# A change to a kernel

A Trainium2 kernel in raw Bass. Each change is traced through the code before it is run; then its result is given, and at the end why.

## The reference

~~~python
import numpy as np
import jax
import jax.numpy as jnp
def _softmax(x, axis=-1):
    return jax.nn.softmax(x, axis=axis)
def _gelu(x):
    return jax.nn.gelu(x, approximate=True)
def _silu(x):
    return jax.nn.silu(x)
def _sigmoid(x):
    return jax.nn.sigmoid(x)
def _layernorm(x, axis=-1, eps=1e-05):
    m = jnp.mean(x, axis=axis, keepdims=True)
    v = jnp.var(x, axis=axis, keepdims=True)
    return (x - m) / jnp.sqrt(v + eps)
def _scatter_add(tgt, idx, src, axis=0):
    return tgt.at[idx].add(src)
def _segment_sum(src, seg, n):
    return jax.ops.segment_sum(src, seg, n)
kernel_name = 'mk_seq_postln_d1_jaxref_r4_cc93b3'
def setup_inputs(seed: int=0):
    np.random.seed(seed)
    _w = jnp.asarray
    def _L0_attn_setup():
        import jax, jax.numpy as jnp
        import numpy as np
        FILTER_ORDER = 64
        def _pos_embedding(seq_len, dim):
            position = jnp.arange(seq_len, dtype=jnp.float32)[:, None]
            div_term = jnp.exp(jnp.arange(0, dim, 2, dtype=jnp.float32) * (-jnp.log(10000.0) / dim))
            ang = position * div_term
            pe = jnp.zeros((seq_len, dim), dtype=jnp.float32)
            pe = pe.at[:, 0::2].set(jnp.sin(ang))
            pe = pe.at[:, 1::2].set(jnp.cos(ang))
            return pe
        key = jax.random.key(seed)
        k1, k2, k3 = jax.random.split(key, 3)
        B, L, D = (4, 1024, 256)
        x = jax.random.normal(k1, (B, L, D), dtype=jnp.float32)
        W1 = jax.random.normal(k2, (FILTER_ORDER, D), dtype=jnp.float32) * (1.0 / np.sqrt(FILTER_ORDER))
        b1 = jnp.zeros((D,), dtype=jnp.float32)
        W2 = jax.random.normal(k3, (D, D), dtype=jnp.float32) * (1.0 / np.sqrt(D))
        b2 = jnp.zeros((D,), dtype=jnp.float32)
        return {'x': x, 'W1': W1, 'b1': b1, 'W2': W2, 'b2': b2}
    _L0_attn_in = _L0_attn_setup()
    def _L0_ffn_setup():
        import jax, jax.numpy as jnp
        import numpy as np
        NUM_EXPERTS = 8
        TOP_K = 2
        CAPACITY_FACTOR = 1.25
        key = jax.random.key(seed)
        ks = jax.random.split(key, 5)
        B, S, D, H, E = (4, 512, 256, 512, NUM_EXPERTS)
        scale = 0.02
        return {'x': jax.random.normal(ks[0], (B, S, D), dtype=jnp.float32), 'gate_w': jax.random.normal(ks[1], (E, D), dtype=jnp.float32) * scale, 'gate_proj_w': jax.random.normal(ks[2], (E, H, D), dtype=jnp.float32) * scale, 'up_proj_w': jax.random.normal(ks[3], (E, H, D), dtype=jnp.float32) * scale, 'down_proj_w': jax.random.normal(ks[4], (E, D, H), dtype=jnp.float32) * scale}
    _L0_ffn_in = _L0_ffn_setup()
    _d = {'L0_attn_x': _L0_attn_in['x'], 'L0_attn_W1': _L0_attn_in['W1'], 'L0_attn_b1': _L0_attn_in['b1'], 'L0_attn_W2': _L0_attn_in['W2'], 'L0_attn_b2': _L0_attn_in['b2'], 'L0_ffn_gate_w': _L0_ffn_in['gate_w'], 'L0_ffn_gate_proj_w': _L0_ffn_in['gate_proj_w'], 'L0_ffn_up_proj_w': _L0_ffn_in['up_proj_w'], 'L0_ffn_down_proj_w': _L0_ffn_in['down_proj_w']}
    _x0 = _d['L0_attn_x']
    _d['L0_attn_x'] = jax.random.normal(jax.random.fold_in(jax.random.key(seed), 1), (2, 2048, 256), dtype=_x0.dtype)
    del _x0
    return _d
def reference(L0_attn_x, L0_attn_W1, L0_attn_b1, L0_attn_W2, L0_attn_b2, L0_ffn_gate_w, L0_ffn_gate_proj_w, L0_ffn_up_proj_w, L0_ffn_down_proj_w):
    def _L0_attn_ref(x, W1, b1, W2, b2):
        import jax, jax.numpy as jnp
        import numpy as np
        FILTER_ORDER = 64
        def _pos_embedding(seq_len, dim):
            position = jnp.arange(seq_len, dtype=jnp.float32)[:, None]
            div_term = jnp.exp(jnp.arange(0, dim, 2, dtype=jnp.float32) * (-jnp.log(10000.0) / dim))
            ang = position * div_term
            pe = jnp.zeros((seq_len, dim), dtype=jnp.float32)
            pe = pe.at[:, 0::2].set(jnp.sin(ang))
            pe = pe.at[:, 1::2].set(jnp.cos(ang))
            return pe
        B, L, D = x.shape
        pos_emb = _pos_embedding(L, FILTER_ORDER)
        h = jax.nn.gelu(pos_emb @ W1 + b1, approximate=False)
        filt = h @ W2 + b2
        n = 2 * L
        x_fft = jnp.fft.rfft(x, n=n, axis=1)
        f_fft = jnp.fft.rfft(filt[None, :, :], n=n, axis=1)
        out = jnp.fft.irfft(x_fft * f_fft, n=n, axis=1)[:, :L, :]
        return out
    def _L0_ffn_ref(x, gate_w, gate_proj_w, up_proj_w, down_proj_w):
        import jax, jax.numpy as jnp
        import numpy as np
        NUM_EXPERTS = 8
        TOP_K = 2
        CAPACITY_FACTOR = 1.25
        B, S, D = x.shape
        E, K = (NUM_EXPERTS, TOP_K)
        T = B * S
        xf = x.reshape(T, D)
        logits = xf @ gate_w.T
        probs = jax.nn.softmax(logits, axis=-1)
        top_p, top_i = jax.lax.top_k(probs, K)
        w = top_p / (jnp.sum(top_p, axis=-1, keepdims=True) + 1e-09)
        capacity = int(CAPACITY_FACTOR * T / E)
        oh = jax.nn.one_hot(top_i, E, dtype=jnp.int32)
        rank = jnp.cumsum(oh, axis=0) - 1
        my_rank = jnp.sum(rank * oh, axis=-1)
        keep = (my_rank < capacity).astype(w.dtype)
        comb = jnp.einsum('tk,tke->te', w * keep, oh.astype(w.dtype))
        out = jnp.zeros_like(xf)
        for e in range(E):
            g = jax.nn.silu(xf @ gate_proj_w[e].T)
            u = xf @ up_proj_w[e].T
            y = g * u @ down_proj_w[e].T
            out = out + comb[:, e:e + 1] * y
        return out.reshape(B, S, D)
    x = L0_attn_x
    x = _layernorm(x + _L0_attn_ref(x, L0_attn_W1, L0_attn_b1, L0_attn_W2, L0_attn_b2), axis=-1)
    x = _layernorm(x + _L0_ffn_ref(x, L0_ffn_gate_w, L0_ffn_gate_proj_w, L0_ffn_up_proj_w, L0_ffn_down_proj_w), axis=-1)
    return x
_drawn_inputs = setup_inputs
def setup_inputs(seed=0):
    import zlib
    import numpy as np
    out = dict(_drawn_inputs(seed))
    spreads = {'L0_attn_b1': (0.0, 0.1), 'L0_attn_b2': (0.0, 0.1)}
    factors = {'L0_ffn_gate_w': 4.017,
     'L0_ffn_gate_proj_w': 3.601,
     'L0_ffn_up_proj_w': 3.581,
     'L0_ffn_down_proj_w': 3.575}
    for name, (base, spread) in spreads.items():
        noise = np.random.default_rng([zlib.crc32(name.encode()), seed]).standard_normal(out[name].shape)
        drawn = base * np.exp(spread * noise) if base else spread * noise
        out[name] = jnp.asarray(drawn.astype(out[name].dtype))
    for name, factor in factors.items():
        out[name] = (out[name] * factor).astype(out[name].dtype)
    return out
~~~

## The kernel

This version passes the check below. Parts that the changes do not touch are left out, as marked.

~~~python
from contextlib import ExitStack
import numpy as np
import concourse.bass as bass
from concourse import mybir
P = 128
B, L, D = 2, 2048, 256
T = B * L
NI = T // P
NB = NI // B
FO = 64
N1, N2 = L // P, P
GD = P // N1
LG = 8
LOADS = D // GD // LG
FILLS = D // GD // 2
CH = 32
NCH = D // CH
E, H, K = 8, 512, 2
CAP = int(1.25 * T / E)
RT = CAP // P
HALF = CAP // 2
ROWS = E * CAP
YS = 8
ZR = 4
DC, HC = D // P, H // P
WPART = DC * H
# ... lines 27 to 30 left out
F16 = mybir.dt.float16
# ... lines 32 to 34 left out
X = mybir.AxisListType.X
def constants():
# ... lines 37 to 48 left out
    across = np.zeros((GD, N1, N1, 2, GD))
    for d in range(GD):
        across[d, :, :, 0, d] = np.cos(th)
# ... lines 52 to 67 stand in the diff
            back[q, :, 0, h, :, q, h] = np.cos(th).T
            back[q, :, 1, h, :, q, h] = -np.sin(th).T
    c["back"] = back.reshape(P, 2 * P).astype(f)
    c["ident"] = np.eye(P, dtype=f)
    c["below"] = np.triu(np.ones((P, P)), 1).astype(f)
    rows = np.zeros((P, K * E * NB + E + E))
    mask = np.ones((K * E, NB))
    mask[:, 0] = 0
    rows[:, 0:K * E * NB] = mask.reshape(-1)
    rows[:, K * E * NB:K * E * NB + E] = np.arange(E) * CAP - 1
# ... lines 78 to 84 stand in the diff
    ctx = ExitStack()
    with ctx:
        def sem(name):
            return ctx.enter_context(nc.semaphore(name))
        def sb(stack, name, shape, dt=F32):
            return stack.enter_context(nc.sbuf_tensor(name, shape, dt))
        xn = sb(ctx, "xn", [P, NI, D])
        c_ident = sb(ctx, "c_ident", [P, P])
        c_below = sb(ctx, "c_below", [P, P])
        c_rows = sb(ctx, "c_rows", [P, K * E * NB + 2 * E])
        c_ones = sb(ctx, "c_ones", [P, P])
        c_gate = sb(ctx, "c_gate", [P, DC, E])
        stats = sb(ctx, "stats", [P, NI, 6])
        lnt = sb(ctx, "lnt", [P, 8, NI])
        w_top = sb(ctx, "w_top", [P, K, NI])
        idx_put = sb(ctx, "idx_put", [P, K, NI], U32)
        idx_get = sb(ctx, "idx_get", [P, K, NI], U32)
        conv = ExitStack()
# ... lines 103 to 111 stand in the diff
        zt = [sb(conv, f"zt{s}", [P, CH * 32]) for s in range(2)]
        w1 = sb(conv, "w1", [FO, D])
# ... lines 114 to 120 stand in the diff
        scan = sb(conv, "scan", [P, K, E, NB])
        rk = sb(conv, "rk", [P, K, E, NB])
# ... lines 123 to 129 stand in the diff
        hT = early[:, 0:DC * L].rearrange("p (c l) -> p c l", c=DC)
        pos = early[0:FO, DC * L:DC * L + L]
        conv.close()
# ... lines 133 to 149 left out
        ps = ctx.enter_context(nc.psum_tensor("ps", [P, 8, 512], F32))
        in_filter, in_across, in_back, in_const = (sem(n) for n in ("in_filter", "in_across", "in_back", "in_const"))
        in_ring = [sem(f"in_ring{s}") for s in range(2)]
        in_mats = [sem(f"in_mats{s}") for s in range(4)]
        fil_stored = [sem(f"fil_stored{c}") for c in range(DC)]
        zero_stored = sem("zero_stored")
        put_done = [sem(f"put_done{k}") for k in range(K)]
        in_xg = [sem(f"in_xg{s}") for s in range(2)]
        in_w = [sem(f"in_w{s}") for s in range(2)]
        y_stored = [sem(f"y_stored{s}") for s in range(2)]
# ... lines 160 to 170 stand in the diff
        xt_full, xth_done, xtl_done = sem("xt_full"), sem("xth_done"), sem("xtl_done")
        wh_done, wl_done = sem("wh_done"), sem("wl_done")
# ... lines 173 to 181 stand in the diff
        xg_v = [t.rearrange("(n j p) d -> n p j d", j=RT, p=P) for t in xg_dram]
# ... lines 183 to 188 stand in the diff
            for dst, src in ((w1[:, :], W1), (bias[:, 0, :], b1), (pos[:, :], posT), (w2[:, :, :], W2), (bias[:, 1, :], b2)):
                sp.dma_start(dst, src).then_inc(in_filter, 16)
            sp.dma_start(c_across[:, :], across).then_inc(in_across, 16)
# ... lines 192 to 204 stand in the diff
                    load_ring(1, l2, s, src_f)
# ... lines 206 to 212 stand in the diff
            for s in range(2):
                load_ring(2, 0, s, src_x[1])
            with sp.Fori(1, N1 // 4) as k4:
                for s in range(4):
                    sp.wait_ge(z_full, 4 * k4 + s - 3)
# ... lines 218 to 275 left out
        def _(pool):
# ... lines 277 to 293 left out
            for k in range(K):
                for s in range(2):
                    pool.wait_ge(y_stored[s], 16 * (E // 2) * (k + 1) + 16)
                for i in range(NI):
                    pool.wait_ge(yg_used, k * NI + i + 1)
                    nc.gpsimd.indirect_dma_start(
                        yg[i % YS][:, :], None, y_dram[k][:, :],
# ... lines 301 to 307 stand in the diff
            act.sem_inc(fhat_done, 2)
            act.sem_inc(fin_done, 2 * YS)
            for s in range(2):
                act.sem_inc(y_stored[s], 16)
# ... lines 312 to 322 left out
                    act.wait_ge(tap_done, n // 4 + 1)
                    act.dma_start(fil_dram[(n // 4) * P:(n // 4 + 1) * P, :], fT[:, n // 4, :]).then_inc(fil_stored[n // 4], 16)
# ... lines 325 to 337 stand in the diff
                nc.scalar.activation(zv[:, bass.ds(2 * k, 2), :], ps[:, 4 + s, :].rearrange("p (r c) -> p r c", r=2),
                                     ACT.Copy).then_inc(z_done, 1)
            def keep_back(b):
                with act.Fori(0, NCH // 2) as c2:
                    for s in range(2):
                        act.wait_ge(back_full, NCH * b + 2 * c2 + s + 1)
                        nc.scalar.activation(xn[:, b * NB:(b + 1) * NB, bass.ds((2 * c2 + s) * CH, CH)],
                                             ps[:, 6 + s, :].rearrange("p (d i) -> p i d", i=NB), ACT.Copy).then_inc(back_kept, 1)
            def keep_turned(b):
# ... lines 347 to 365 stand in the diff
                act.wait_ge(fil_stored[c], 16)
            keep_x1(1, x1f)
            with act.Fori(0, N1 // 2) as k2:
                for s in range(2):
                    k = 2 * k2 + s
                    act.wait_ge(fwd_full, k + 1)
                    nc.scalar.activation(fhat[:, bass.ds(k, 1), :, :].rearrange("p a r d -> p (a r d)"), ps[:, s, :],
                                         ACT.Copy).then_inc(fhat_done, 1)
            with act.Fori(0, N1 // 2) as k2:
# ... lines 375 to 394 stand in the diff
                nc.scalar.activation(
                    xth[s][:, :, 2 * j * P:(2 * j + w) * P].rearrange("p c (t r) -> p t c r", t=w),
                    ps[:, 4 + j % 2, 0:w * D].rearrange("p (t c r) -> p t c r", t=w, c=DC), ACT.Copy).then_inc(xth_done, 1)
# ... lines 398 to 443 left out
                keep_y(2 * E - 1, 1, t)
            with act.Fori(0, NI // YS // 2) as g2:
# ... lines 446 to 453 stand in the diff
                                             bias=lnt[:, 7, u * YS + j:u * YS + j + 1],
                                             scale=lnt[:, 6, u * YS + j:u * YS + j + 1]).then_inc(fin_done, 1)
        @block.tensor
        def _(pe):
            pe.sem_inc(x1_full, 8)
            pe.sem_inc(xt_full, 2 * XT_PER)
            mm = nc.tensor.matmul
# ... lines 461 to 466 left out
            for n in range(DC * 4):
                pe.wait_ge(h_done, DC * 4)
                if n >= 4:
                    pe.wait_ge(f_done, n - 3)
                for c in range(DC):
# ... lines 472 to 479 stand in the diff
                            pe.wait_ge(x1_done, FILLS * m + 8 * l2 + 4 * s + j + 1)
                            for g in range(2):
                                last = mm(ps[:, j, g * 256:(g + 1) * 256], ring[s][:, 2 * j + g, :], c_across[:, :],
# ... lines 483 to 496 stand in the diff
            def inverse(b, k, s, ms):
# ... lines 498 to 508 stand in the diff
                        pe.wait_ge(zt_done, NCH * b + 2 * c2 + s + 1)
                        pe.wait_ge(back_kept, NCH * b + 2 * c2 + s + 1)
                        zs = zt[s].rearrange("p (d h i) -> p h d i", h=2, i=NB)
                        for h in range(2):
                            last = mm(ps[:, 6 + s, :], c_back[:, h, :], zs[:, h], start=(h == 0), stop=(h == 1))
# ... lines 514 to 542 stand in the diff
            go_across(1)
            pe.wait_ge(x1_done, 4 + 2 * FILLS)
            with pe.Fori(0, N1 // 4) as k4:
                for s in range(4):
                    pe.wait_ge(fhat_done, 4 * k4 + s + 1)
                    forward(0, 4 * k4 + s, x1f, s % 2, s)
            pe.wait_ge(fhat_done, 2 + N1)
            pe.wait_ge(in_back, 16)
# ... lines 551 to 575 stand in the diff
            def turn(n, s, j):
                if j == 0:
# ... lines 578 to 580 left out
                for t in range(2 * j, min(2 * j + 2, RT)):
                    for c in range(DC):
                        o = (t % 2) * D + c * P
                        last = nc.tensor.transpose(ps[:, 4 + j % 2, o:o + P], xg[s][:, t, c * P:(c + 1) * P], c_ident[:, :])
# ... lines 585 to 591 left out
            def down(n, e, s, t):
# ... lines 593 to 596 left out
                for c in range(HC):
                    off = 2 * WPART + c * D
                    last = split_mm(ps[:, 6 + (RT * s + t) % 2, 0:D], ah[s][:, c, t * P:(t + 1) * P], al[s][:, c, t * P:(t + 1) * P],
                                    wslice(wh, e, off, D), wslice(wl, e, off, D), c == 0, c == HC - 1)
                last.then_inc(y_full, 1)
            def expert(n, e, s, turn_next=True, last_rows=True, last_e=None):
                pe.wait_ge(xtl_done, XT_PER * (n + 1))
                pe.wait_ge(wl_done, 2 + 3 * e + 2)
                for j in range(Q_PER):
                    pe.wait_ge(a_done, Q_PER * n + j + 1)
                    r = slice((j % 2) * HALF, (j % 2 + 1) * HALF)
                    for part in range(2):
                        for c in range(DC):
                            off = part * WPART + c * H + (j // 2) * P
                            last = split_mm(ps[:, 2 * (j % 2) + part, 0:HALF], wslice(wh, e, off, P), wslice(wl, e, off, P),
# ... lines 612 to 632 left out
            for t in range(RT):
                down(2 * E - 1, E - 1, 1, t)
# ... lines 635 to 645 stand in the diff
                dve.wait_ge(y_ready, 2 * n + 2)
                xs = ps[:, s, :].rearrange("p (r d) -> p r d", r=2)
                fs = fhat[:, bass.ds(k, 1), :, :].rearrange("p a r d -> p (a r) d")
                v.tensor_tensor(prod[s][:, 0], xs, fs, ALU.mult).then_inc(prod_done, 1)
                v.tensor_tensor(prod[s][:, 1], xs[:, ::-1, :], fs, ALU.mult).then_inc(prod_done, 1)
                dve.wait_ge(prod_done, 2 * n + 6)
                dve.wait_ge(z_done, n + 3)
                for w, op in ((0, ALU.subtract), (1, ALU.add)):
                    v.tensor_tensor(yhat[s][:, w, :], prod[s][:, w, 0], prod[s][:, w, 1], op).then_inc(y_ready, 1)
# ... lines 655 to 672 left out
            def moments(b):
                lo, hi = b * NB, (b + 1) * NB
                dve.wait_ge(back_kept, 2 + NCH * (b + 1))
                with dve.Fori(lo, hi) as i:
                    v.bn_stats(stats[:, bass.ds(i, 1), :].rearrange("p a c -> p (a c)"),
                               xn[:, bass.ds(i, 1), :].rearrange("p a c -> p (a c)")).then_inc(st_done, 1)
                dve.wait_ge(st_done, hi)
                for n, step in enumerate(norm_steps(stats[:, lo:hi], lo, hi)):
# ... lines 681 to 688 stand in the diff
            def step(ins):
                ins.then_inc(r_step, 1)
                count[0] += 1
                dve.wait_ge(r_step, count[0])
            def ie(k):
                return rt[:, k, :].rearrange("p (i e) -> p i e", e=E)
            def over_e(ap):
                return ap.unsqueeze(2).to_broadcast([P, NB, E])
            def flat(t):
                return t.rearrange("p k e i -> p (k e i)")
# ... lines 699 to 709 stand in the diff
                step(v.tensor_tensor(ie(0), ie(0), scale, ALU.mult))
# ... lines 711 to 732 stand in the diff
                step(v.tensor_tensor(red[:, 3], red[:, 0], red[:, 1], ALU.add))
                v.tensor_tensor(idx_put[:, :, b * NB:(b + 1) * NB], red[:, 3], red[:, 2], ALU.add).then_inc(idx_ready, 1)
            def weigh(b):
                mine = slice(b * NB, (b + 1) * NB)
                step(v.tensor_scalar(red[:, 5], red[:, 0], float(CAP), None, ALU.is_le))
                step(v.tensor_tensor(idx_get[:, :, mine], red[:, 3], red[:, 5], ALU.mult))
                step(v.tensor_reduce(small[:, 1, :], ie(2), X, ALU.add))
                step(v.reciprocal(small[:, 2, :], small[:, 1, :]))
                step(v.tensor_tensor(red[:, 4], small[:, 3:5, :], small[:, 2, :].unsqueeze(1).to_broadcast([P, K, NB]), ALU.mult))
                step(v.tensor_tensor(small[:, 6, :], red[:, 4, 0], red[:, 4, 1], ALU.add))
                step(v.tensor_scalar(small[:, 6, :], small[:, 6, :], 1e-9, None, ALU.add))
                step(v.reciprocal(small[:, 7, :], small[:, 6, :]))
                step(v.tensor_tensor(w_top[:, :, mine], red[:, 4], small[:, 7, :].unsqueeze(1).to_broadcast([P, K, NB]), ALU.mult))
                step(v.tensor_tensor(w_top[:, :, mine], w_top[:, :, mine], red[:, 5], ALU.mult))
# ... lines 747 to 768 stand in the diff
            dve.sem_inc(gate_done, 1)
            def turn_lo(n, s, j):
# ... lines 771 to 773 left out
                v.tensor_tensor(cols(xtl[s]), ps[:, 4 + j % 2, 0:w * D].rearrange("p (t c r) -> p t c r", t=w, c=DC),
                                cols(xth[s]), ALU.subtract).then_inc(xtl_done, 1)
            def weights_lo(e, parity, j):
                s = (3 * parity + j) % 2
                dve.wait_ge(wh_done, 3 * e + j + 1)
                part = lambda t: t[:, bass.ds(e, 1), j * WPART:(j + 1) * WPART].rearrange("p a c -> p (a c)")
# ... lines 780 to 825 left out
            with dve.Fori(0, NI // YS // 2) as g2:
                for u in range(2):
# ... lines 828 to 834 stand in the diff
                            add_choice(1, YS * g + j, g, j, to=fin[u][:, j, :])
                        if j:
                            dve.wait_ge(yg_used, YS + NI + YS * g + j)
# ... lines 838 to 852 stand in the diff
           L0_ffn_up_proj_w, L0_ffn_down_proj_w):
    import concourse.bacc as bacc
# ... lines 855 to 873 left out
    build(nc, out=out, **aps)
    r = run_bass_kernel_spmd(nc, [{f"in_{k}": v for k, v in arrays.items()}], core_ids=[0])
    return r.results[0]["out_y"].reshape(B, L, D)
~~~

## The check

Each version is built for the chip and then run in the instruction-level simulator with its race detector on. The run must end, and the outputs must be finite and agree with the reference within bounds. A version can fail by a data race, a semaphore race, a deadlock, NaN or inf, wrong values, a read of memory that it has not written, or a refusal by the build. The simulator fills memory that was never written with NaN and refuses most reads of bytes that still belong to an earlier tile. The race detector takes semaphore waits and drains, with what follows from them, as order. Queue order serves between TensorE's matmuls and transposes, except in the row-tile case below; on another engine it does not order a compute instruction's write after an earlier compute instruction's read, whatever the distance. It also counts as data races, when nothing orders them, two engines on one PSUM bank and 32-partition quadrant, reads included; two matmuls from different row tiles of one tiling mode into one bank and quadrant; and two Pool instructions in which different Q7 cores both read or both write the same 16 partitions, the cores being counted from each operand's start partition. A wait on an engine's compute instruction covers its earlier compute instructions. Most reads of SBUF or PSUM bytes last written under another tensor's name are refused, padding included.

## Change 1, to the kernel above

~~~diff
--- before.py
+++ after.py
@@ -52,16 +52,19 @@
         across[d, :, :, 1, d] = -np.sin(th)
     c["across"] = across.reshape(P, 2 * N1 * GD).astype(f)
     n2 = np.arange(N2, dtype=np.float64)
-    within = np.zeros((N1, P, 6, P))
+    forward, inverse = np.zeros((N1, P, 3, P)), np.zeros((N1, P, 3, P))
     for k in range(N1):
         ph = 2 * np.pi * np.outer(n2, k + 0.25 + N1 * n2) / L
-        within[k, :, 0] = np.cos(ph)
-        within[k, :, 1] = -np.sin(ph)
-        within[k, :, 2] = np.sin(ph)
-        within[k, :, 3] = np.cos(ph).T / L
-        within[k, :, 4] = np.sin(ph).T / L
-        within[k, :, 5] = -np.sin(ph).T / L
-    c["within"] = within.reshape(N1, P, 6 * P).astype(f)
+        forward[k, :, 0] = np.cos(ph)
+        forward[k, :, 1] = -np.sin(ph)
+        forward[k, :, 2] = np.sin(ph)
+        inverse[k, :, 0] = np.cos(ph).T / L
+        inverse[k, :, 1] = np.sin(ph).T / L
+        inverse[k, :, 2] = -np.sin(ph).T / L
+    high = forward.astype(np.float16)
+    low = (forward - high).astype(np.float16)
+    c["forward"] = np.stack([high, low], axis=3).reshape(N1, P, 6 * P)
+    c["inverse"] = inverse.reshape(N1, P, 3 * P).astype(f)
     back = np.zeros((4, N1, 2, 2, N1, 4, 2))
     for q in range(4):
         for h in range(2):
@@ -78,7 +81,7 @@
     rows[:, K * E * NB + E:] = E - np.arange(E)
     c["rows"] = rows.astype(f)
     return c
-def build(nc, xT, W1, b1, W2, b2, gateT, experts, posT, across, within, back, ident, below, rows, out):
+def build(nc, xT, W1, b1, W2, b2, gateT, experts, posT, across, forward, inverse, back, ident, below, rows, out):
     fil_dram = nc.dram_tensor("fil_dram", (D, L), F32, kind="Internal").ap()
     xg_dram = [nc.dram_tensor(f"xg{k}_dram", (ROWS, D), F32, kind="Internal").ap() for k in range(K)]
     y_dram = [nc.dram_tensor(f"y{k}_dram", (ROWS, D), F32, kind="Internal").ap() for k in range(K)]
@@ -103,9 +106,13 @@
         c_across = sb(conv, "c_across", [P, 2 * N1 * GD])
         c_back = sb(conv, "c_back", [P, 2, P])
         ring = [sb(conv, f"ring{s}", [P, LG, N2]) for s in range(2)]
+        over = ExitStack()
+        x1f = [sb(over, f"x1f{part}", [P, 2 * N1, D], F16) for part in "hl"]
+        over.close()
         bufa = sb(conv, "bufa", [P, 2 * N1 * D])
-        x1b = sb(conv, "x1b", [P, 2 * N1, D])
-        mats = [sb(conv, f"mats{s}", [P, 6, P]) for s in range(4)]
+        x1b = [sb(conv, f"x1b{part}", [P, 2 * N1, D], F16) for part in "hl"]
+        matf = [sb(conv, f"matf{s}", [P, 3, 2, P], F16) for s in range(4)]
+        mati = [sb(conv, f"mati{s}", [P, 3, P]) for s in range(4)]
         fhat = sb(conv, "fhat", [P, N1, 2, D])
         prod = [sb(conv, f"prod{s}", [P, 2, 2, D]) for s in range(2)]
         yhat = [sb(conv, f"yhat{s}", [P, 2, D]) for s in range(2)]
@@ -114,7 +121,7 @@
         w2 = sb(conv, "w2", [P, DC, D])
         bias = sb(conv, "bias", [P, 2, DC])
         zeros = sb(conv, "zeros", [P, ZR * D])
-        xts = [sb(conv, f"xts{s}", [P, 2, DC, P]) for s in range(2)]
+        xts = [sb(conv, f"xts{s}", [P, 2, DC, P]) for s in range(3)]
         rt = sb(conv, "rt", [P, 8, NB * E])
         small = sb(conv, "small", [P, 8, NB])
         oh = sb(conv, "oh", [P, K, E, NB])
@@ -123,7 +130,6 @@
         red = sb(conv, "red", [P, 6, K, NB])
         tot = sb(conv, "tot", [P, B, K * E])
         gsum = sb(conv, "gsum", [P, E])
-        x1f = bufa.rearrange("p (k d) -> p k d", k=2 * N1)
         z = bufa.rearrange("p (c k) -> p c k", k=2 * N1)
         fT = bufa[:, 0:DC * L].rearrange("p (c l) -> p c l", c=DC)
         early = fhat.rearrange("p k r d -> p (k r d)")
@@ -160,11 +166,12 @@
         in_yg = [sem(f"in_yg{s}") for s in range(YS)]
         out_stored = sem("out_stored")
         h_full, h_done, f_full, f_done, tap_done, zeros_set = (sem(n) for n in ("h_full", "h_done", "f_full", "f_done", "tap_done", "zeros_set"))
+        x1h_done = sem("x1h_done")
         x1_full, x1_done = sem("x1_full"), sem("x1_done")
         fwd_full, fhat_done, prod_done, y_ready = (sem(n) for n in ("fwd_full", "fhat_done", "prod_done", "y_ready"))
         z_full, z_done = sem("z_full"), sem("z_done")
         zt_done, back_full, back_kept = sem("zt_done"), sem("back_full"), sem("back_kept")
-        st_done, ln_step, sq_done = sem("st_done"), sem("ln_step"), sem("sq_done")
+        st_done, ln_step = sem("st_done"), sem("ln_step")
         cols_turned, xts_done, logits_full, normed, gsum_full = (sem(n) for n in ("cols_turned", "xts_done", "logits_full", "normed", "gsum_full"))
         r_step, e_ready, e_done, tot_ready, base_full, idx_ready, gate_done = (sem(n) for n in (
             "r_step", "e_ready", "e_done", "tot_ready", "base_full", "idx_ready", "gate_done"))
@@ -173,9 +180,10 @@
         gu_full, s_done, a_done, ah_done, al_done = (sem(n) for n in ("gu_full", "s_done", "a_done", "ah_done", "al_done"))
         y_full, y_done = sem("y_full"), sem("y_done")
         yg_used = sem("yg_used")
-        fin_step, fin_var, fin_sq, fin_scale, fin_done = (sem(n) for n in ("fin_step", "fin_var", "fin_sq", "fin_scale", "fin_done"))
+        fin_step, fin_scale, fin_done = sem("fin_step"), sem("fin_scale"), sem("fin_done")
         XT_PER = (RT + 1) // 2
         Q_PER = 2 * HC
+        TURNED = (4, 5, 7)
         TURNS_AT = {1: (0, 1), 3: (2,)}
         src_x = xT.rearrange("b (s g p) (n m) -> b s (p n) g m", s=LOADS, g=LG, n=N1)
         src_f = fil_dram.rearrange("(s g p) (n m) -> s (p n) g m", s=LOADS, g=LG, n=N1)
@@ -183,6 +191,8 @@
         y_v = [t.rearrange("(n j p) d -> n p j d", j=RT, p=P) for t in y_dram]
         xg_zero = [t.rearrange("(p n r) d -> n p (r d)", p=P, r=ZR) for t in xg_dram]
         out_v = out.rearrange("(b p i) d -> b p i d", b=B, p=P)
+        def x1_columns(t, j4, s):
+            return t[:, :, bass.ds(8 * GD * j4 + s * 2 * GD, 2 * GD)].rearrange("p k (g d) -> p k g d", g=2)
         block = ctx.enter_context(nc.Block())
         @block.sync
         def _(sp):
@@ -192,13 +202,15 @@
             def load_ring(m, l2, s, src):
                 sp.wait_ge(x1_full, 4 * (LOADS * m + 2 * l2 + s) + 4)
                 sp.dma_start(ring[s][:, :, :], src[2 * l2 + s]).then_inc(in_ring[s], 16)
-            def load_mats(s, k, parts=6):
-                sp.dma_start(mats[s][:, 0:parts, :], within[k].rearrange("p (m c) -> p m c", m=6)[:, 0:parts]).then_inc(in_mats[s], 16)
+            def load_mats(s, k, both=True):
+                sp.dma_start(matf[s].rearrange("p m h c -> p (m h c)"), forward[k]).then_inc(in_mats[s], 16)
+                if both:
+                    sp.dma_start(mati[s].rearrange("p m c -> p (m c)"), inverse[k]).then_inc(in_mats[s], 16)
             for l2 in range(LOADS // 2):
                 for s in range(2):
                     load_ring(0, l2, s, src_x[0])
             for s in range(4):
-                load_mats(s, s, 3)
+                load_mats(s, s, both=False)
             for l2 in range(LOADS // 2):
                 sp.wait_ge(fil_stored[l2], 16)
                 for s in range(2):
@@ -206,7 +218,7 @@
             with sp.Fori(1, N1 // 4) as k4:
                 for s in range(4):
                     sp.wait_ge(fwd_full, 4 * k4 + s - 3)
-                    load_mats(s, 4 * k4 + s, 3)
+                    load_mats(s, 4 * k4 + s, both=False)
             for s in range(4):
                 sp.wait_ge(fwd_full, N1 + s - 3)
                 load_mats(s, s)
@@ -301,7 +313,6 @@
                         bass.IndirectOffsetOnAxis(ap=idx_get[:, k, i:i + 1], axis=0)).then_inc(in_yg[i % YS], 16)
         @block.scalar
         def _(act):
-            act.sem_inc(x1_done, 4)
             act.sem_inc(z_done, 4)
             act.sem_inc(back_kept, 2)
             act.sem_inc(y_done, 2)
@@ -325,13 +336,12 @@
             act.dma_start(c_back[:, :, :], back.rearrange("p (h m) -> p h m", h=2)).then_inc(in_back, 16)
             for dst, src in ((c_ident[:, :], ident), (c_below[:, :], below), (c_rows[:, :], rows), (c_gate[:, :, :], gateT)):
                 act.dma_start(dst, src).then_inc(in_const, 16)
-            def keep_x1(m, buf, lo=0, hi=FILLS // 4):
-                with act.Fori(lo, hi) as j4:
+            def keep_x1(m, buf):
+                with act.Fori(0, FILLS // 4) as j4:
                     for s in range(4):
                         act.wait_ge(x1_full, 8 + FILLS * m + 4 * j4 + s + 1)
-                        nc.scalar.activation(
-                            buf[:, :, bass.ds(8 * GD * j4 + s * 2 * GD, 2 * GD)].rearrange("p k (g d) -> p k g d", g=2),
-                            ps[:, s, :].rearrange("p (g k d) -> p k g d", g=2, d=GD), ACT.Copy).then_inc(x1_done, 1)
+                        nc.scalar.activation(x1_columns(buf[0], j4, s), ps[:, s, :].rearrange("p (g k d) -> p k g d", g=2, d=GD),
+                                             ACT.Copy).then_inc(x1h_done, 1)
             zv = z.rearrange("p c k -> p k c")
             def keep_z(b, k, s):
                 act.wait_ge(z_full, b * N1 + k + 1)
@@ -347,19 +357,15 @@
                 for q in range(NB // 2):
                     n = b * (NB // 2) + q
                     act.wait_ge(cols_turned, n + 1)
-                    if n >= 2:
-                        act.wait_ge(logits_full, n - 1)
-                    nc.scalar.activation(xts[q % 2][:, :, :, :].rearrange("p t c r -> p (t c r)"), ps[:, 4 + q % 2, :], ACT.Copy).then_inc(xts_done, 1)
-            def normalise(b):
-                act.wait_ge(ln_step, 9 * (b + 1))
-                act.wait_ge(cols_turned, NB // 2 * (b + 1))
-                for i in range(b * NB, (b + 1) * NB):
+                    if n >= 3:
+                        act.wait_ge(logits_full, n - 2)
+                    nc.scalar.activation(xts[q % 3][:, :, :, :].rearrange("p t c r -> p (t c r)"), ps[:, TURNED[q % 3], :], ACT.Copy).then_inc(xts_done, 1)
+            def normalise(lo, hi):
+                for i in range(lo, hi):
                     nc.scalar.activation(xn[:, i, :], xn[:, i, :], ACT.Identity, bias=lnt[:, 7, i:i + 1], scale=lnt[:, 6, i:i + 1]).then_inc(normed, 1)
-            def deviation(b):
-                act.wait_ge(ln_step, 9 * b + 6)
-                nc.scalar.activation(lnt[:, 5, b * NB:(b + 1) * NB], lnt[:, 3, b * NB:(b + 1) * NB], ACT.Sqrt).then_inc(sq_done, 1)
             def exps(b):
                 act.wait_ge(e_ready, b + 1)
+                act.wait_ge(cols_turned, NB // 2 * (b + 1))
                 nc.scalar.activation(rt[:, 2, :], rt[:, 1, :], ACT.Exp).then_inc(e_done, 1)
             keep_x1(0, x1b)
             for c in range(DC):
@@ -375,20 +381,19 @@
                 for s in range(2):
                     keep_z(0, 2 * k2 + s, s)
             keep_back(0)
-            keep_x1(2, x1b, 0, FILLS // 8)
-            deviation(0)
+            keep_x1(2, x1b)
             keep_turned(0)
             exps(0)
-            keep_x1(2, x1b, FILLS // 8, FILLS // 4)
-            normalise(0)
-            with act.Fori(0, N1 // 2) as k2:
+            for k in range(4):
+                keep_z(1, k, k % 2)
+                normalise(k * NB // 4, (k + 1) * NB // 4)
+            with act.Fori(2, N1 // 2) as k2:
                 for s in range(2):
                     keep_z(1, 2 * k2 + s, s)
             keep_back(1)
             keep_turned(1)
-            deviation(1)
             exps(1)
-            normalise(1)
+            normalise(NB, 2 * NB)
             def turn_hi(n, s, j):
                 w = 2 if 2 * j + 1 < RT else 1
                 act.wait_ge(xt_full, 2 * XT_PER + XT_PER * n + j + 1)
@@ -446,8 +451,6 @@
                 for u in range(2):
                     g = 2 * g2 + u
                     r = slice(u * YS, (u + 1) * YS)
-                    act.wait_ge(fin_var, g + 1)
-                    nc.scalar.activation(lnt[:, 5, r], lnt[:, 3, r], ACT.Sqrt).then_inc(fin_sq, 1)
                     act.wait_ge(fin_scale, g + 1)
                     for j in range(YS):
                         nc.scalar.activation(xn[:, bass.ds(YS * g + j, 1), :].rearrange("p a d -> p (a d)"), fin[u][:, j, :], ACT.Identity,
@@ -472,8 +475,8 @@
                     last = mm(ps[:, 4 + n % 4, :], w2[:, c, (n // 4) * P:(n // 4 + 1) * P],
                               hT[:, c, (n % 4) * 512:(n % 4 + 1) * 512], start=(c == 0), stop=(c == DC - 1))
                 last.then_inc(f_full, 1)
-            def go_across(m, lo=0, hi=LOADS // 2):
-                with pe.Fori(lo, hi) as l2:
+            def go_across(m):
+                with pe.Fori(0, LOADS // 2) as l2:
                     for s in range(2):
                         pe.wait_ge(in_ring[s], 16 * (LOADS // 2 * m + l2 + 1))
                         for j in range(4):
@@ -483,14 +486,20 @@
                                           start=True, stop=True)
                             last.then_inc(x1_full, 1)
             def forward(m, k, buf, s, ms):
-                pe.wait_ge(in_mats[ms], 4 * (N1 * m + k - ms) + 16)
-                re = buf[:, bass.ds(2 * k, 1), :].rearrange("p a c -> p (a c)")
-                im = buf[:, bass.ds(2 * k + 1, 1), :].rearrange("p a c -> p (a c)")
-                w = mats[ms]
-                mm(ps[:, s, 0:D], w[:, 0, :], re, start=True, stop=False)
-                mm(ps[:, s, 0:D], w[:, 2, :], im, start=False, stop=True)
-                mm(ps[:, s, D:2 * D], w[:, 1, :], re, start=True, stop=False)
-                mm(ps[:, s, D:2 * D], w[:, 0, :], im, start=False, stop=True).then_inc(fwd_full, 1)
+                if isinstance(m, int) and m == 0:
+                    pe.wait_ge(in_mats[ms], 4 * (k - ms) + 16)
+                else:
+                    pe.wait_ge(in_mats[ms], 4 * N1 + 8 * (N1 * (m - 1) + k - ms) + 32)
+                (reh, imh), (rel, iml) = ([t[:, bass.ds(2 * k + j, 1), :].rearrange("p a c -> p (a c)") for j in range(2)] for t in buf)
+                def product(o, terms):
+                    for n, (j, xhi, xlo) in enumerate(terms):
+                        whi, wlo = matf[ms][:, j, 0, :], matf[ms][:, j, 1, :]
+                        mm(o, whi, xhi, start=(n == 0), stop=False)
+                        mm(o, whi, xlo, start=False, stop=False)
+                        last = mm(o, wlo, xhi, start=False, stop=(n == 1))
+                    return last
+                product(ps[:, s, 0:D], ((0, reh, rel), (2, imh, iml)))
+                product(ps[:, s, D:2 * D], ((1, reh, rel), (0, imh, iml))).then_inc(fwd_full, 1)
             def forward_x(b, k, s, ms):
                 pe.wait_ge(prod_done, 2 * (N1 * b + k) + 2)
                 forward(1 + b, k, x1b, s, ms)
@@ -498,11 +507,11 @@
                 n = N1 * b + k
                 pe.wait_ge(y_ready, 4 + 2 * n + 2)
                 pe.wait_ge(z_done, n + 3)
-                w = mats[ms]
-                mm(ps[:, 4 + s, 0:D], w[:, 3, :], yhat[s][:, 0, :], start=True, stop=False)
-                mm(ps[:, 4 + s, 0:D], w[:, 5, :], yhat[s][:, 1, :], start=False, stop=True)
-                mm(ps[:, 4 + s, D:2 * D], w[:, 4, :], yhat[s][:, 0, :], start=True, stop=False)
-                mm(ps[:, 4 + s, D:2 * D], w[:, 3, :], yhat[s][:, 1, :], start=False, stop=True).then_inc(z_full, 1)
+                w = mati[ms]
+                mm(ps[:, 4 + s, 0:D], w[:, 0, :], yhat[s][:, 0, :], start=True, stop=False)
+                mm(ps[:, 4 + s, 0:D], w[:, 2, :], yhat[s][:, 1, :], start=False, stop=True)
+                mm(ps[:, 4 + s, D:2 * D], w[:, 1, :], yhat[s][:, 0, :], start=True, stop=False)
+                mm(ps[:, 4 + s, D:2 * D], w[:, 0, :], yhat[s][:, 1, :], start=False, stop=True).then_inc(z_full, 1)
             def go_back(b):
                 with pe.Fori(0, NCH // 2) as c2:
                     for s in range(2):
@@ -514,29 +523,29 @@
                         last.then_inc(back_full, 1)
             def logits(b):
                 pe.wait_ge(back_kept, 2 + NCH * (b + 1))
-                for q in range(NB // 2 + 1):
+                for q in range(NB // 2 + 2):
                     n = b * (NB // 2) + q
                     if q < NB // 2:
-                        if n >= 2:
-                            pe.wait_ge(xts_done, n - 1)
+                        if n >= 3:
+                            pe.wait_ge(xts_done, n - 2)
                         for s in range(2):
                             for c in range(DC):
                                 o = s * D + c * P
-                                last = nc.tensor.transpose(ps[:, 4 + q % 2, o:o + P], xn[:, b * NB + 2 * q + s, c * P:(c + 1) * P], c_ident[:, :])
+                                last = nc.tensor.transpose(ps[:, TURNED[q % 3], o:o + P], xn[:, b * NB + 2 * q + s, c * P:(c + 1) * P], c_ident[:, :])
                         last.then_inc(cols_turned, 1)
-                    if q:
-                        pe.wait_ge(xts_done, n)
+                    if q >= 2:
+                        pe.wait_ge(xts_done, n - 1)
                         for s in range(2):
-                            i = 2 * (q - 1) + s
+                            i = 2 * (q - 2) + s
                             for c in range(DC):
-                                last = mm(ps[:, 6, i * E:(i + 1) * E], xts[(q - 1) % 2][:, s, c, :], c_gate[:, c, :],
+                                last = mm(ps[:, 6, i * E:(i + 1) * E], xts[(q - 2) % 3][:, s, c, :], c_gate[:, c, :],
                                           start=(c == 0), stop=(c == DC - 1), skip_group_check=True)
                         last.then_inc(logits_full, 1)
             def ranks_base(b):
                 pe.wait_ge(tot_ready, b + 1)
-                last = mm(ps[:, 7, 0:K * E], c_below[:, :], tot[:, b, :], start=True, stop=(b == 0))
+                last = mm(ps[:, 6, 2 * P:2 * P + K * E], c_below[:, :], tot[:, b, :], start=True, stop=(b == 0), skip_group_check=True)
                 if b:
-                    last = mm(ps[:, 7, 0:K * E], c_ones[:, :], tot[:, 0, :], start=False, stop=True)
+                    last = mm(ps[:, 6, 2 * P:2 * P + K * E], c_ones[:, :], tot[:, 0, :], start=False, stop=True, skip_group_check=True)
                 last.then_inc(base_full, 1)
             pe.wait_ge(in_across, 16)
             go_across(0)
@@ -551,25 +560,26 @@
             for b in range(B):
                 pe.wait_ge(x1_done, 4 + (2 + b) * FILLS)
                 forward_x(b, 0, 0, 0)
-                with pe.Fori(0, N1 // 4 - 1) as k4:
-                    for j in range(4):
-                        forward_x(b, 4 * k4 + j + 1, (j + 1) % 2, (j + 1) % 4)
-                        inverse(b, 4 * k4 + j, j % 2, j)
+                for lo, hi in ((0, 2), (2, N1 // 4 - 1)):
+                    with pe.Fori(lo, hi) as k4:
+                        for j in range(4):
+                            forward_x(b, 4 * k4 + j + 1, (j + 1) % 2, (j + 1) % 4)
+                            inverse(b, 4 * k4 + j, j % 2, j)
+                    if b == 1 and lo == 0:
+                        ranks_base(0)
                 for k in range(N1 - 4, N1):
                     if k + 1 < N1:
                         forward_x(b, k + 1, (k + 1) % 2, (k + 1) % 4)
                     inverse(b, k, k % 2, k % 4)
                 go_back(b)
                 if b == 0:
-                    go_across(2, 0, LOADS // 4)
+                    go_across(2)
                     pe.wait_ge(in_const, 64)
                     pe.wait_ge(zeros_set, 2)
                     logits(0)
                     for c in range(DC):
-                        last = mm(ps[:, 7, 2 * P:2 * P + E], c_ones[:, :], c_gate[:, c, :], start=(c == 0), stop=(c == DC - 1))
+                        last = mm(ps[:, 6, 3 * P:3 * P + E], c_ones[:, :], c_gate[:, c, :], start=(c == 0), stop=(c == DC - 1), skip_group_check=True)
                     last.then_inc(gsum_full, 1)
-                    go_across(2, LOADS // 4, LOADS // 2)
-                    ranks_base(0)
                 else:
                     logits(1)
                     ranks_base(1)
@@ -635,11 +645,18 @@
         @block.vector
         def _(dve):
             v = nc.vector
+            dve.sem_inc(x1_done, 4)
             dve.sem_inc(prod_done, 4)
             dve.sem_inc(wl_done, 2)
             dve.sem_inc(a_done, 2)
             dve.sem_inc(y_ready, 4)
             dve.sem_inc(al_done, 2)
+            def keep_x1(m, buf):
+                with dve.Fori(0, FILLS // 4) as j4:
+                    for s in range(4):
+                        dve.wait_ge(x1h_done, FILLS * m + 4 * j4 + s + 1)
+                        v.tensor_tensor(x1_columns(buf[1], j4, s), ps[:, s, :].rearrange("p (g k d) -> p k g d", g=2, d=GD),
+                                        x1_columns(buf[0], j4, s), ALU.subtract).then_inc(x1_done, 1)
             def multiply(b, k, s):
                 n = N1 * b + k
                 dve.wait_ge(fwd_full, N1 + n + 1)
@@ -681,8 +698,7 @@
                     if n:
                         dve.wait_ge(ln_step, 9 * b + n)
                     step().then_inc(ln_step, 1)
-                dve.wait_ge(sq_done, b + 1)
-                v.reciprocal(lnt[:, 6, lo:hi], lnt[:, 5, lo:hi]).then_inc(ln_step, 1)
+                v.tensor_scalar(lnt[:, 6, lo:hi], lnt[:, 3, lo:hi], -0.5, None, ALU.mult).then_inc(ln_step, 1)
                 dve.wait_ge(ln_step, 9 * b + 8)
                 v.scalar_tensor_tensor(lnt[:, 7, lo:hi], lnt[:, 4, lo:hi], -1.0, lnt[:, 6, lo:hi], ALU.mult, ALU.mult).then_inc(ln_step, 1)
             count = [0]
@@ -699,11 +715,11 @@
             KEI = K * E * NB
             first_of = c_rows[:, KEI + E:KEI + 2 * E].unsqueeze(1).to_broadcast([P, NB, E])
             region = c_rows[:, KEI:KEI + E].unsqueeze(1).unsqueeze(3).to_broadcast([P, K, E, NB])
-            def choose(b):
+            def scores(b):
                 mean, scale = (over_e(lnt[:, n, b * NB:(b + 1) * NB]) for n in (4, 6))
                 if b == 0:
                     dve.wait_ge(gsum_full, 1)
-                    step(v.tensor_copy(gsum[:, :], ps[:, 7, 2 * P:2 * P + E]))
+                    step(v.tensor_copy(gsum[:, :], ps[:, 6, 3 * P:3 * P + E]))
                 step(v.tensor_tensor(ie(7), mean, gsum[:, :].unsqueeze(1).to_broadcast([P, NB, E]), ALU.mult))
                 dve.wait_ge(logits_full, NB // 2 * (b + 1))
                 step(v.tensor_tensor(rt[:, 0, :], ps[:, 6, 0:NB * E], rt[:, 7, :], ALU.subtract))
@@ -711,22 +727,23 @@
                 step(v.tensor_reduce(small[:, 0, :], ie(0), X, ALU.max))
                 v.tensor_tensor(ie(1), ie(0), over_e(small[:, 0, :]), ALU.subtract).then_inc(e_ready, 1)
                 dve.wait_ge(e_done, b + 1)
-                for k in range(K):
-                    e_k, top = ie((2, 4)[k]), small[:, 3 + k, :]
-                    step(v.tensor_reduce(top, e_k, X, ALU.max))
-                    step(v.tensor_tensor(ie(5), e_k, over_e(top), ALU.is_equal))
-                    step(v.tensor_tensor(ie(6), ie(5), first_of, ALU.mult))
-                    step(v.tensor_reduce(small[:, 5, :], ie(6), X, ALU.max))
-                    step(v.tensor_tensor(oh[:, k].rearrange("p e i -> p i e"), first_of, over_e(small[:, 5, :]), ALU.is_equal))
-                    if k == 0:
-                        step(v.scalar_tensor_tensor(ie(4), oh[:, 0].rearrange("p e i -> p i e"), -2.0, ie(2), ALU.mult, ALU.add))
+            def pick(b, k):
+                e_k, top = ie((2, 4)[k]), small[:, 3 + k, :]
+                step(v.tensor_reduce(top, e_k, X, ALU.max))
+                step(v.tensor_tensor(ie(5), e_k, over_e(top), ALU.is_equal))
+                step(v.tensor_tensor(ie(6), ie(5), first_of, ALU.mult))
+                step(v.tensor_reduce(small[:, 5, :], ie(6), X, ALU.max))
+                step(v.tensor_tensor(oh[:, k].rearrange("p e i -> p i e"), first_of, over_e(small[:, 5, :]), ALU.is_equal))
+                if k == 0:
+                    step(v.scalar_tensor_tensor(ie(4), oh[:, 0].rearrange("p e i -> p i e"), -2.0, ie(2), ALU.mult, ALU.add))
+            def count_up(b):
                 step(v.tensor_tensor_scan(flat(scan), c_rows[:, 0:KEI], flat(oh), 0.0, ALU.mult, ALU.add))
                 v.tensor_copy(tot[:, b, :], scan[:, :, :, NB - 1].rearrange("p k e -> p (k e)")).then_inc(tot_ready, 1)
                 step(v.tensor_tensor(rk[:, :], region, oh[:, :], ALU.mult))
                 step(v.tensor_reduce(red[:, 1], rk[:, :].rearrange("p k e i -> p k i e"), X, ALU.add))
             def place(b):
                 dve.wait_ge(base_full, b + 1)
-                step(v.tensor_tensor(rk[:, :], scan[:, :], ps[:, 7, 0:K * E].rearrange("p (k e) -> p k e", k=K).unsqueeze(3).to_broadcast([P, K, E, NB]), ALU.add))
+                step(v.tensor_tensor(rk[:, :], scan[:, :], ps[:, 6, 2 * P:2 * P + K * E].rearrange("p (k e) -> p k e", k=K).unsqueeze(3).to_broadcast([P, K, E, NB]), ALU.add))
                 step(v.tensor_tensor(rk[:, :], rk[:, :], oh[:, :], ALU.mult))
                 step(v.tensor_reduce(red[:, 0], rk[:, :].rearrange("p k e i -> p k i e"), X, ALU.add))
                 step(v.tensor_scalar(red[:, 2], red[:, 0], float(CAP), OUT_OF_RANGE, ALU.is_gt, ALU.mult))
@@ -747,22 +764,37 @@
             for c in range(DC):
                 dve.wait_ge(f_done, 4 * c + 1)
                 v.tensor_scalar(fT[:, c, 0:1], fT[:, c, 0:1], 1.0, None, ALU.add).then_inc(tap_done, 1)
+            keep_x1(0, x1b)
+            keep_x1(1, x1f)
             dve.wait_ge(fhat_done, 2 + N1)
             with dve.Fori(0, N1 // 2) as k2:
                 for s in range(2):
                     multiply(0, 2 * k2 + s, s)
             turn_back(0)
+            keep_x1(2, x1b)
             moments(0)
             dve.wait_ge(in_const, 64)
-            choose(0)
-            place(0)
-            weigh(0)
-            with dve.Fori(0, N1 // 2) as k2:
+            for k in range(12):
+                multiply(1, k, k % 2)
+                if k == 0:
+                    scores(0)
+                elif k in (2, 4):
+                    pick(0, k // 2 - 1)
+                elif k == 6:
+                    count_up(0)
+                elif k == 9:
+                    place(0)
+                elif k == 11:
+                    weigh(0)
+            with dve.Fori(6, N1 // 2) as k2:
                 for s in range(2):
                     multiply(1, 2 * k2 + s, s)
             turn_back(1)
             moments(1)
-            choose(1)
+            scores(1)
+            for k in range(K):
+                pick(1, k)
+            count_up(1)
             place(1)
             weigh(1)
             dve.wait_ge(zero_stored, 16 * K * (ROWS // P // ZR))
@@ -828,7 +860,7 @@
                     g = 2 * g2 + u
                     st = stats[:, u * YS:(u + 1) * YS, :]
                     r = slice(u * YS, (u + 1) * YS)
-                    steps = YS + 7
+                    steps = YS + 8
                     dve.wait_ge(fin_done, YS * g + YS)
                     for j in range(YS + 1):
                         if j < YS:
@@ -838,15 +870,9 @@
                             v.bn_stats(st[:, j - 1, :], fin[u][:, j - 1, :]).then_inc(fin_step, 1)
                     dve.wait_ge(fin_step, g * steps + YS)
                     for n, step_ in enumerate(norm_steps(st, u * YS, (u + 1) * YS)):
-                        ins = step_()
-                        if n == 5:
-                            ins.then_inc(fin_var, 1)
-                            dve.wait_ge(fin_var, g + 1)
-                        else:
-                            ins.then_inc(fin_step, 1)
-                            dve.wait_ge(fin_step, g * steps + YS + (n + 1 if n < 5 else n))
-                    dve.wait_ge(fin_sq, g + 1)
-                    v.reciprocal(lnt[:, 6, r], lnt[:, 5, r]).then_inc(fin_step, 1)
+                        step_().then_inc(fin_step, 1)
+                        dve.wait_ge(fin_step, g * steps + YS + n + 1)
+                    v.tensor_scalar(lnt[:, 6, r], lnt[:, 3, r], -0.5, None, ALU.mult).then_inc(fin_step, 1)
                     dve.wait_ge(fin_step, (g + 1) * steps)
                     v.scalar_tensor_tensor(lnt[:, 7, r], lnt[:, 4, r], -1.0, lnt[:, 6, r], ALU.mult, ALU.mult).then_inc(fin_scale, 1)
 def kernel(L0_attn_x, L0_attn_W1, L0_attn_b1, L0_attn_W2, L0_attn_b2, L0_ffn_gate_w, L0_ffn_gate_proj_w,
~~~

### Trace

1. The hunks in order.
- `within` becomes `forward` (fp16 high and low) and `inverse` (fp32).
- The `build` signature follows.
- `x1f`/`x1b` become fp16 pairs. `x1f` is laid over `bufa`, and `mats` becomes `matf` plus `mati`.
- `xts` gets three slots. The `x1f` view of `bufa` goes.
- `x1h_done` is new; `sq_done`, `fin_var` and `fin_sq` go. `TURNED = (4, 5, 7)` and `x1_columns` are new.
- `load_mats` issues one or two DMAs.
- ScalarE: `keep_x1` writes the high half, the `xts` waits change, `normalise` is split between `keep_z` calls, and both Sqrt activations go.
- TensorE: `forward` does three products per term, `inverse` uses `mati`, `logits` goes three deep, and gsum and base move from bank 7 to bank 6. `go_across(2)` is whole, and `ranks_base(0)` sits inside batch 1.
- VectorE: `keep_x1` writes the low half. `reciprocal` becomes `tensor_scalar(..., -0.5, None, ALU.mult)` in two places. `choose` is split and interleaved with `multiply(1, k)`, and `steps = YS + 8`.

2. Constants and layout. `np.stack([high, low], axis=3)` gives (16, 128, 3, 2, 128), which matches `matf` [P, 3, 2, P]. Per partition `mats` took 3072 B; `matf` and `mati` take 1536 B each. `x1b` stays at 2 x 16384 B. The `x1f` pair is 32768 B, exactly `bufa`. Only `xts` grows, by 2048 B. The nested names `forward` and `inverse` are local to the TensorE function, so `forward[k]` in the sync function still means the DRAM operand. How `kernel` declares dtypes is left out.

3. Are bytes under `x1f` read by another name? `fT` in `bufa` is stored first; ScalarE waits `fil_stored[c]` before `keep_x1(1, x1f)`. VectorE writes the low half after `x1h_done`. `z` overwrites it only after `z_full`, which follows the filter's forward matmuls, and `turn_back` reads bytes written through `bufa`. Closed.

4. `in_mats` for slot 0. The filter loads k = 0, 4, 8, 12 add 64 = `4 * N1`. Batch 0, k = 0 waits 64 + 32 = 96, and k = 4 waits 128. Batch 1, k = 0 waits 64 + 8*16 + 32 = 224, the ninth load in all: 64 + 5*32. Closed.

5. Banks 0-3 in `keep_x1`. ScalarE reads bank s and increments `x1h_done`; VectorE waits `FILLS * m + 4 * j4 + s + 1`, reads bank s and increments `x1_done`. TensorE refills on `x1_done`, now preset to 4 by VectorE. Each bank has one user at a time. VectorE reaches `keep_x1(0)` after its `tap_done` instructions, which is what ScalarE's filter stores need. Closed by `dve.wait_ge(x1h_done, ...)`.

6. `forward` accumulates: start only at n = 0 on whi*xhi, stop at n = 1 on wlo*xhi. Both halves of bank s run one after the other, so the second start clears no open group. All operands are fp16. Closed.

7. `logits` slots. At n = 3, bank 4 is reused after `xts_done` >= 1, and `xts[0]` after `logits_full` >= 1. At n = 8 (batch 1, q = 0) the wait is only `xts_done` >= 6, while slot 0 was last used by n = 6. Is that a race? TensorE ended `logits(0)` with n = 9 and waited `xts_done` >= 8. ScalarE reaches `keep_turned(1)` only after `back_full` of `go_back(1)`, which TensorE issues after `logits(0)`. Both ends close.

8. Bank 6 now holds logits 0:128, base at 256 and gsum at 384. VectorE first reads it after `gsum_full`, behind every logits matmul. `ranks_base(0)` waits `tot_ready` >= 1, which follows VectorE's reads in `scores(0)`. `go_back(1)` writes banks 6 and 7 after `zt_done` of `turn_back(1)`, which VectorE issues after `place(0)`. A start clears written-bits only, as the Trainium skill says in "PSUM — Partial Sum Buffer", so the logits data stays. Closed.

9. Deadlock in the interleave. `multiply(1, 0)` waits `z_done` 19; 4 + 16 = 20 are there. `scores(0)` waits `e_done`; ScalarE is at `exps(0)`, needing `e_ready` and `cols_turned` 8, both reached. `multiply(1, 2)` waits `z_done` 21, given by `keep_z(1, 0)` after `exps(0)`. TensorE stops at `ranks_base(0)` after forward 8 and inverse 7. Inverse 7 needs `multiply(1, 7)`, and `tot_ready` comes after `multiply(1, 6)`. `place(0)` sits after `multiply(1, 9)`, whose forward follows `ranks_base(0)`. No cycle. The place where the second half of the ring loads is issued is left out.

10. `normalise` lost its waits. `exps(b)` waits `e_ready`, behind the VectorE write of `lnt[:, 7]`, and `cols_turned` 8(b+1), behind the transposes that read `xn`. Closed.

11. Step counts. The old `steps = YS + 7` with one step sent to `fin_var` gives seven norm steps. Now YS + 7 + 1 = YS + 8 agrees. In `moments`, 7 + 1 + 1 = 9 agrees, and step n = 6 waits for n = 5, so `lnt[:, 3]` is visible before its read. Closed for ordering.

12. The value of the scale. Before, `lnt[:, 5] = Sqrt(lnt[:, 3])` and `lnt[:, 6] = reciprocal(lnt[:, 5])`, so `lnt[:, 3]` holds the variance with epsilon and `lnt[:, 6]` is var^-0.5. `norm_steps` is not in the diff. Now `v.tensor_scalar(lnt[:, 6, lo:hi], lnt[:, 3, lo:hi], -0.5, None, ALU.mult)` gives -0.5 * var. A power would give var^-0.5; a product does not. With var = 100 the scale is -50 instead of 0.1. Both layernorms are wrong on every row.

13. Does it stay finite? The position row has squared norm 32, so the preactivation variance is 32/64 = 0.5. Gelu leaves a mean square near 0.18, and the filter taps have about that variance. The convolution at position l then has variance near 0.18*l, about 370 at the end. The normalised value becomes about 0.5 * 370^1.5 = 3600 times a unit normal, up to roughly 15000, which fits fp16.

14. Gate and up weights have deviation about 0.02*3.6 = 0.072. The products have deviation 3600 * 16 * 0.072, about 4100 each. `silu(g) * u` reaches about 1.7e7. Even at l near 300 (var 54), x is about 200, g and u about 230, and products reach 5e4 and more. The fp16 limit is 65504.

15. `down` feeds `ah` and `al` with the split weights. Their allocation is left out, but `F16` exists in the kernel before the change and the high/low splits are its evident use. A high part of 1.7e7 in fp16 is inf, and the low part, product minus high, is the opposite inf. `split_mm` adds both with the same weights, so inf and -inf meet and give NaN. The combine and the last moments carry it to `out`. The Exp of the gate logits stays finite, since the row maximum is subtracted before it.

16. Weighing. No race, deadlock or stale read showed. The certain fault is `ALU.mult` in place of the inverse root in both normalisations. Wrong values are certain. With fp16 halves the expert product overflows for many tokens, so the expected report is NaN or inf. If the unseen `ah` had a wider range, the same fault would show as finite wrong values.

Verdict before the run: it produces NaN or inf (chance of passing: 2 in 100).

### Result

The version produced NaN or inf.

~~~text
NonfiniteError: ah0 has 5127 nonfinite elements, 12.517089843750002%
~~~

## Trying a fix

Step 12 found the product in place of the inverse root, and steps 13 to 15 its overflow. `ah0` is the fp16 high half named there; 5127 nonfinite elements at 12.517 percent means 40960 in all, P times `HALF`. Both scales need an exponent of -0.5.

~~~diff
--- before.py
+++ after.py
@@ -699,5 +699,5 @@
                         dve.wait_ge(ln_step, 9 * b + n)
                     step().then_inc(ln_step, 1)
-                v.tensor_scalar(lnt[:, 6, lo:hi], lnt[:, 3, lo:hi], -0.5, None, ALU.mult).then_inc(ln_step, 1)
+                v.tensor_scalar(lnt[:, 6, lo:hi], lnt[:, 3, lo:hi], -0.5, None, ALU.pow).then_inc(ln_step, 1)
                 dve.wait_ge(ln_step, 9 * b + 8)
                 v.scalar_tensor_tensor(lnt[:, 7, lo:hi], lnt[:, 4, lo:hi], -1.0, lnt[:, 6, lo:hi], ALU.mult, ALU.mult).then_inc(ln_step, 1)
@@ -873,5 +873,5 @@
                         step_().then_inc(fin_step, 1)
                         dve.wait_ge(fin_step, g * steps + YS + n + 1)
-                    v.tensor_scalar(lnt[:, 6, r], lnt[:, 3, r], -0.5, None, ALU.mult).then_inc(fin_step, 1)
+                    v.tensor_scalar(lnt[:, 6, r], lnt[:, 3, r], -0.5, None, ALU.pow).then_inc(fin_step, 1)
                     dve.wait_ge(fin_step, (g + 1) * steps)
                     v.scalar_tensor_tensor(lnt[:, 7, r], lnt[:, 4, r], -1.0, lnt[:, 6, r], ALU.mult, ALU.mult).then_inc(fin_scale, 1)
~~~

With `ALU.pow` both lines give the inverse root of the value that the old Sqrt read, so normalised rows have unit scale and the expert products fit fp16. Instruction count, operands and semaphores stay as traced. The risks are that `pow` is not the name of the operation, and a fault in the unseen final phase or in the fp16 filter and signal halves that the overflow hid. Both weigh little. Chance of passing: 90 in 100.

The patched version was refused by the build.

~~~text
DOES NOT COMPILE: (TensorScalarPtr: I-6351)Source Kernel "kernel:"File "kernel.py",line 701 [INTERNAL_ERROR] [NCC_IXCG864] ISA check failed
 6# 0x0000561A734F759B in bin/walrus_driver
[cut]
~~~

### A second try, on top of the first

The first try named the overflow correctly, but its patch fell short: the build refuses it before any value can be computed. The message puts NCC_IXCG864, "ISA check failed", on instruction I-6351, a TensorScalarPtr at line 701 of `kernel.py`, and is cut after its stack. The `ALU.mult` form had been built there, so `ALU.pow` on VectorE is the likely refused part, and the final phase carries the same form. A repair must supply var^-0.5 from operations that the build accepts. The change set the fault off by dropping both Sqrt activations, for which no printed VectorE operation stands in. So the Sqrt on ScalarE and `reciprocal` return with one semaphore each, `sq_done` and `fin_sq`; `fin_var` stays gone, since ScalarE can wait on `fin_step`.

~~~diff
--- before.py
+++ after.py
@@ -172,5 +172,5 @@
         z_full, z_done = sem("z_full"), sem("z_done")
         zt_done, back_full, back_kept = sem("zt_done"), sem("back_full"), sem("back_kept")
-        st_done, ln_step = sem("st_done"), sem("ln_step")
+        st_done, ln_step, sq_done = sem("st_done"), sem("ln_step"), sem("sq_done")
         cols_turned, xts_done, logits_full, normed, gsum_full = (sem(n) for n in ("cols_turned", "xts_done", "logits_full", "normed", "gsum_full"))
         r_step, e_ready, e_done, tot_ready, base_full, idx_ready, gate_done = (sem(n) for n in (
@@ -181,5 +181,5 @@
         y_full, y_done = sem("y_full"), sem("y_done")
         yg_used = sem("yg_used")
-        fin_step, fin_scale, fin_done = sem("fin_step"), sem("fin_scale"), sem("fin_done")
+        fin_step, fin_sq, fin_scale, fin_done = (sem(n) for n in ("fin_step", "fin_sq", "fin_scale", "fin_done"))
         XT_PER = (RT + 1) // 2
         Q_PER = 2 * HC
@@ -364,4 +364,7 @@
                 for i in range(lo, hi):
                     nc.scalar.activation(xn[:, i, :], xn[:, i, :], ACT.Identity, bias=lnt[:, 7, i:i + 1], scale=lnt[:, 6, i:i + 1]).then_inc(normed, 1)
+            def deviation(b):
+                act.wait_ge(ln_step, 9 * b + 6)
+                nc.scalar.activation(lnt[:, 5, b * NB:(b + 1) * NB], lnt[:, 3, b * NB:(b + 1) * NB], ACT.Sqrt).then_inc(sq_done, 1)
             def exps(b):
                 act.wait_ge(e_ready, b + 1)
@@ -383,4 +386,5 @@
             keep_back(0)
             keep_x1(2, x1b)
+            deviation(0)
             keep_turned(0)
             exps(0)
@@ -393,4 +397,5 @@
             keep_back(1)
             keep_turned(1)
+            deviation(1)
             exps(1)
             normalise(NB, 2 * NB)
@@ -452,4 +457,6 @@
                     g = 2 * g2 + u
                     r = slice(u * YS, (u + 1) * YS)
+                    act.wait_ge(fin_step, g * (YS + 8) + YS + 7)
+                    nc.scalar.activation(lnt[:, 5, r], lnt[:, 3, r], ACT.Sqrt).then_inc(fin_sq, 1)
                     act.wait_ge(fin_scale, g + 1)
                     for j in range(YS):
@@ -699,5 +706,6 @@
                         dve.wait_ge(ln_step, 9 * b + n)
                     step().then_inc(ln_step, 1)
-                v.tensor_scalar(lnt[:, 6, lo:hi], lnt[:, 3, lo:hi], -0.5, None, ALU.pow).then_inc(ln_step, 1)
+                dve.wait_ge(sq_done, b + 1)
+                v.reciprocal(lnt[:, 6, lo:hi], lnt[:, 5, lo:hi]).then_inc(ln_step, 1)
                 dve.wait_ge(ln_step, 9 * b + 8)
                 v.scalar_tensor_tensor(lnt[:, 7, lo:hi], lnt[:, 4, lo:hi], -1.0, lnt[:, 6, lo:hi], ALU.mult, ALU.mult).then_inc(ln_step, 1)
@@ -873,5 +881,6 @@
                         step_().then_inc(fin_step, 1)
                         dve.wait_ge(fin_step, g * steps + YS + n + 1)
-                    v.tensor_scalar(lnt[:, 6, r], lnt[:, 3, r], -0.5, None, ALU.pow).then_inc(fin_step, 1)
+                    dve.wait_ge(fin_sq, g + 1)
+                    v.reciprocal(lnt[:, 6, r], lnt[:, 5, r]).then_inc(fin_step, 1)
                     dve.wait_ge(fin_step, (g + 1) * steps)
                     v.scalar_tensor_tensor(lnt[:, 7, r], lnt[:, 4, r], -1.0, lnt[:, 6, r], ALU.mult, ALU.mult).then_inc(fin_scale, 1)
~~~

The Sqrt and `reciprocal` pair was accepted and exact enough before the change. `deviation(0)` follows ScalarE's `keep_x1(2, x1b)`, which VectorE needs before `moments(0)`, so no cycle forms. In the last phase `fin_step` passes YS + 7 before `fin_sq` is waited for, and the count per group stays YS + 8. A fault in the fp16 halves or the new interleave, hidden so far by the overflow, is the main risk. Chance of passing: 88 in 100.

The patched version passed the check.

The pass confirms both orderings and the values with the Sqrt and `reciprocal` pair back; the patched version was not run on a chip. It cures the fault. It gives up the removal of Sqrt from ScalarE. Waiting for YS + 7 also gives up the overlap of the last Sqrt with the seventh norm step, which `fin_var` allowed. No run tested the second layernorm's hunk alone, or `ALU.pow` in another form of the instruction.

## Why change 1 failed

The deciding rule comes from the code. Before the change, `ACT.Sqrt` followed by `v.reciprocal` made `lnt[:, 6]` var^-0.5, and any replacement has to return that value. An immediate of -0.5 is an exponent only if the operation is a power; under `ALU.mult` it is a factor.

The second failure has another rule: an operation that is right in arithmetic must also be one that the build accepts for that instruction. With `ALU.pow` as the edit at both places, the build stopped at the one in `moments`; the operation in that instruction is the reason, since the same line with `ALU.mult` was built and nothing else in it differs.

A chip would be harmed by the product too: it evaluates the same product, and even without overflow the normalisation is wrong (not run).

The trace in hindsight. Step 12 decided it: it set the old pair `ACT.Sqrt` and `reciprocal` beside `-0.5, None, ALU.mult` and found a product where a power was needed. The semaphore counts in steps 4, 7, 9 and 11 hold. Step 15 rested on the left-out allocation of `ah`; the nonfinite elements in `ah0` bear it out. Step 9 left one ring-load line open, and the patched version, which keeps that schedule, settles it for the simulator. Step 12 said that a power would give the right value, which holds as arithmetic; whether the build takes such an instruction was not asked there, and the first try met that question.

To carry over. When a change replaces a square root and reciprocal by one VectorE instruction with an immediate, evaluate it for one real variance, check that the ALU operation is a power and not a product, and carry the result's size to the first fp16 tile. Then check that the build accepts the operation in that instruction; if it does not, keep the square root and reciprocal, or find another accepted form that returns the same value.
